# A change to a kernel

A Trainium2 kernel in raw Bass. Each change is traced through the code before it is run; then its result is given, and at the end why.

## The inputs

From the reference program:

~~~python
kernel_name = 'mk_adj_ffn_d1_adj_r2_9b5b9e'
~~~

The reference program's inputs, by name, type and shape:

~~~text
x: float32 [64, 128, 256]
adj: float32 [128, 128]
L0_gnn_w3_w: float32 [256, 512]
L0_gnn_w3_b: float32 [256]
L0_gnn_u3_w: float32 [256, 256]
L0_gnn_u3_b: float32 [256]
L0_gnn_w4_w: float32 [256, 512]
L0_gnn_w4_b: float32 [256]
L0_gnn_w5_w: float32 [256, 512]
L0_gnn_w5_b: float32 [256]
L0_gnn_u5_w: float32 [256, 256]
L0_gnn_u5_b: float32 [256]
L0_ffn_W_fc1: float32 [512, 256]
L0_ffn_b_fc1: float32 [512]
L0_ffn_W_in: float32 [2048, 512]
L0_ffn_conv_w: float32 [1024, 4]
L0_ffn_conv_b: float32 [1024]
L0_ffn_W_xproj: float32 [64, 1024]
L0_ffn_W_dt: float32 [1024, 32]
L0_ffn_b_dt: float32 [1024]
L0_ffn_A_log: float32 [1024, 16]
L0_ffn_D: float32 [1024]
L0_ffn_W_out: float32 [512, 1024]
L0_ffn_W_fc2: float32 [256, 512]
L0_ffn_b_fc2: float32 [256]
~~~

## The kernel

This version passes the check below. Parts that the changes do not touch are left out, as marked.

~~~python
from collections import namedtuple
from contextlib import ExitStack
import concourse.bass as bass
from concourse import mybir
F32 = mybir.dt.float32
BF16 = mybir.dt.bfloat16
ALU = mybir.AluOpType
ACT = mybir.ActivationFunctionType
P = 128
B, L, D = 64, 128, 256
DM, DI, NS, DR = 512, 1024, 16, 32
TAPS = 4
GB = 2
G = B // GB
W = GB * L
F = D // P
M4 = DM // P
C = DI // P
Q = 4
NQ = NS // Q
STEPS = C * NQ
ROUNDS = 3
EPS = 1e-5
CAP = 30.0
GU = 2 + 5 * ROUNDS
PU_X, PU_DT, PU_B, PU_C = C, C + 1, C + 1 + C // 2, C + 1 + C // 2 + NS // 2
PU = PU_C + NS // 2
AT_T0, AT_ROUND, ROUND_STEPS = 2, 3, 8
AT_X1, AT_NORM2, AT_TX = 27, 29, 30
AT_U = 4
AT_X = AT_U + C + 3
AT_DT = AT_X + 2
AT_MIN = AT_DT + C // 2 + 1
AT_EXP, AT_MAX, AT_DU0 = AT_MIN + 1, AT_MIN + 3, AT_MIN + 4
AT_C = STEPS - 1
AT_B = AT_C - NQ
AT_SAVE = 8
AT_GATE7, AT_OUT, AT_ADD = 2, 3, 5
COLS = {}
_n = 0
for _name, _width in (("w3b", F), ("u3b", F), ("w4b", F), ("w5b", F), ("u5b", F), ("bfc1", M4),
# ... lines 42 to 44 left out
NCOLS = _n
Group = namedtuple("Group", "n half par")
def stage_group(j, h, lag):
    par = (h - lag) % 2
    g = Group(2 * j + (h - lag), j + (h - lag - par) // 2, par)
    return None if isinstance(g.n, int) and not 0 <= g.n < G else g
def bodies(eng, body):
    def one(j, h):
        body(*(stage_group(j, h, lag) for lag in range(4)))
    for i in range(4):
        one(i // 2, i % 2)
    with eng.Fori(2, G // 2) as j:
        one(j, 0)
        one(j, 1)
    for i in range(G, G + 3):
        one(i // 2, i % 2)
def wait(eng, sem, value):
    if not isinstance(value, int) or value > 0:
        eng.wait_ge(sem, value)
def build(nc, x, adjT, w3T, w4T, w5T, u3T, u5T, fc1, winT, wxT, wdtT, wout, fc2T, bfc2, cols, out):
    ctx = ExitStack()
    with ctx:
        def sb(name, shape, dt=F32):
            return ctx.enter_context(nc.sbuf_tensor(name, shape, dt))
        def ps(name, shape, dt=F32):
            return ctx.enter_context(nc.psum_tensor(name, shape, dt))
        def sem(name):
            return ctx.enter_context(nc.semaphore(name))
        adj_sb = sb("adj_sb", [P, L])
        w3s = sb("w3s", [P, F, D])
        w43 = sb("w43", [P, F, D])
        w5s = sb("w5s", [P, F, D])
        u3 = sb("u3", [P, F, D])
        u5h = sb("u5h", [P, F, D])
# ... lines 79 to 81 left out
        wf = sb("wf", [P, C, D])
        sel = sb("sel", [96, 2 * NS, P], BF16)
        ident = sb("ident", [P, P])
        par = sb("par", [P, NCOLS])
# ... lines 86 to 97 left out
        h_tok = sb("h_tok", [P, GB, D])
        hT = sb("hT", [P, F, W])
        a_sb = sb("a_sb", [P, F, W])
        tz = sb("tz", [P, F, W])
        tr = sb("tr", [P, F, W])
        hv = sb("hv", [P, F, W])
        x1 = sb("x1", [P, GB, D])
        x1b = sb("x1b", [P, 2, GB, D])
        xnT = sb("xnT", [P, F, W])
# ... lines 107 to 112 left out
        sz2 = sb("sz2", [P, 2, C, W])
        delta = sb("delta", [P, 2, C, W])
        sp = sb("sp", [P, C, W])
# ... lines 116 to 125 left out
        yp = ps("yp", [P, 2, 2, W])
        gb = ps("gb", [P, 2, W])
# ... lines 128 to 144 left out
        rstd_done = sem("rstd_done")
        normed = sem("normed")
        gnn_mm = sem("gnn_mm")
        gnn_read = sem("gnn_read")
# ... lines 149 to 153 left out
        proj_mm = sem("proj_mm")
        proj_read = sem("proj_read")
        conv_step = sem("conv_step")
        uth_done = sem("uth_done")
        u2_done = sem("u2_done")
# ... lines 159 to 167 left out
        delta_done = sem("delta_done")
# ... lines 169 to 175 left out
        summed = sem("summed")
        y_read = sem("y_read")
        y_gated = sem("y_gated")
        out_mm = sem("out_mm")
        out_added = sem("out_added")
        block = ctx.enter_context(nc.Block())
        LOADS = [(adj_sb[:, :], adjT), (par[:, :], cols),
# ... lines 183 to 194 left out
        N_LOAD = 16 * len(LOADS)
        N_CONST = 7
        N_PREP = 16
        N_WIN = F * (2 * DI // 512)
        N_WF = C // 2
        N_FUSED = N_WIN + N_WF + 1
        def col(name, i=0, n=1):
            a = COLS[name][0] + i
            return par[:, a:a + n]
# ... lines 204 to 206 left out
        def _(sp_eng):
            for dst, src in LOADS:
                sp_eng.dma_start(dst, src).then_inc(s_load, 16)
            def body(gn, pr, sc, tl):
                if gn:
                    wait(sp_eng, gnn_read, GU * gn.n - 2 * GU + GU - 1)
                    sp_eng.dma_start(xin[:, gn.par, :, :], x_v[gn.n]).then_inc(x_landed[gn.par], 16)
                if tl:
                    wait(sp_eng, out_added, tl.n + 1)
                    sp_eng.dma_start(out_v[tl.n], x1b[:, tl.par, :, :]).then_inc(out_stored, 16)
            bodies(sp_eng, body)
            sp_eng.wait_ge(out_stored, 16 * G)
        @block.tensor
        def _(pe):
# ... lines 221 to 250 left out
            pe.wait_ge(s_kept, N_FUSED)
            pe.wait_ge(s_const, N_CONST)
            pe.wait_ge(s_prep, N_PREP)
            def gates(pairs, first):
                for fo in range(F):
                    for i, (w, t) in enumerate(pairs):
                        for fi in range(F):
                            last = mm(gb[:, fo, :], w[:, fi, fo * P:(fo + 1) * P], t[:, fi, :],
                                      start=(first and fo == 0 and i == 0 and fi == 0),
                                      stop=(i == len(pairs) - 1 and fi == F - 1), skip_group_check=True)
                return last
            def gnn(g, n):
                def bank(use):
                    wait(pe, gnn_read, GU * g.n + use)
                if n == AT_T0:
                    pe.wait_ge(normed, 2 * g.n + 1)
                    bank(0)
                    for b in range(GB):
                        for f in range(F):
                            last = nc.tensor.transpose(gb[:, f, b * L:(b + 1) * L],
                                                       h_tok[:, b, f * P:(f + 1) * P], ident[:, :])
                    last.then_inc(gnn_mm, 1)
                k, at = divmod(n - AT_ROUND, ROUND_STEPS)
                if 0 <= k < ROUNDS:
                    if at == 0:
                        bank(1 + 5 * k)
                        for f in range(F):
                            for b in range(GB):
                                last = mm(gb[:, f, b * L:(b + 1) * L], h_tok[:, b, f * P:(f + 1) * P],
                                          adj_sb[:, :], start=True, stop=True, skip_group_check=True)
                        last.then_inc(gnn_mm, 1)
                    if at == 1:
                        bank(2 + 5 * k)
                        gates([(w3s, a_sb), (u3, hT)], True).then_inc(gnn_mm, 1)
                    if at == 2:
                        bank(3 + 5 * k)
                        gates([(w43, a_sb)], False).then_inc(gnn_mm, 1)
                    if at == 4:
                        bank(4 + 5 * k)
                        pe.wait_ge(rh_done, ROUNDS * g.n + k + 1)
                        gates([(w5s, a_sb), (u5h, tr)], True).then_inc(gnn_mm, 1)
                    if at == 7:
                        bank(5 + 5 * k)
                        pe.wait_ge(h_new, ROUNDS * g.n + k + 1)
                        gt = gb[:, :, :].rearrange("p a w -> p (a w)")
                        for b in range(GB):
                            for f in range(F):
                                last = nc.tensor.transpose(gt[:, b * D + f * P:b * D + (f + 1) * P],
                                                           hT[:, f, b * L:(b + 1) * L], ident[:, :])
                        last.then_inc(gnn_mm, 1)
                if n == AT_TX:
                    pe.wait_ge(normed, 2 * g.n + 2)
                    bank(GU - 1)
                    for b in range(GB):
                        for f in range(F):
                            last = nc.tensor.transpose(gb[:, f, b * L:(b + 1) * L],
                                                       h_tok[:, b, f * P:(f + 1) * P], ident[:, :])
                    last.then_inc(gnn_mm, 1)
            def proj_bank(g, use):
                wait(pe, proj_read, PU * g.n + use)
            def proj(g, n):
                p, z = divmod(n - AT_U, 2)
                if 0 <= p < C // 2:
                    if n == AT_U:
                        pe.wait_ge(gnn_read, GU * g.n + GU)
                    proj_bank(g, 2 * p + z)
                    for i in range(2):
                        e = (z * C + 2 * p + i) * P
                        for f in range(F):
                            last = mm(pb[:, i, :], win[:, f, e:e + P], xnT[:, f, :],
                                      start=(i == 0 and f == 0), stop=(f == F - 1), skip_group_check=True)
                    last.then_inc(proj_mm, 1)
                if n == AT_X:
                    pe.wait_ge(u2_done, C // 2 * g.n + C // 2)
                    proj_bank(g, PU_X)
                    for c in range(C):
                        last = mm(pb[0:2 * NS + DR, 0, :], wx[:, c, :], u2[:, g.par, c, :],
                                  start=(c == 0), stop=(c == C - 1))
                    last.then_inc(proj_mm, 1)
                p = n - AT_DT
                if 0 <= p < C // 2:
                    pe.wait_ge(dt_done, g.n + 1)
                    proj_bank(g, PU_DT + p)
                    for i in range(2):
                        c = 2 * p + i
                        last = mm(pb[:, i, :], wdt[:, c * P:(c + 1) * P], dt_sb[:, :],
                                  start=(i == 0), stop=True, skip_group_check=True)
                    last.then_inc(proj_mm, 1)
# ... lines 339 to 344 left out
            def rows(sc, pr, n, r):
                if pr and AT_B <= n < AT_C:
                    if n == AT_B and r == 0:
                        pe.wait_ge(split_done, pr.n + 1)
                    spread(pr, PU_B, 0, n - AT_B, r)
                if pr and n == AT_C:
                    spread(pr, PU_C, NS, 0, r)
                if sc and n < NQ - 1:
                    spread(sc, PU_C, NS, n + 1, r)
            def state_sum(g, m):
                c, q = divmod(m, NQ)
                if q == 0:
                    wait(pe, y_read, C * g.n + c - 1)
                    if c == 1:
                        wait(pe, out_added, g.n)
                src = hs if m % 2 else hc
                pe.wait_ge(hc_odd if m % 2 else hc_even, STEPS // 2 * g.n + m // 2 + 1)
                for s in range(Q):
                    last = mm(yp[:, c % 2, 0, :], ident[:, :], src[:, m // 2 % 2, s, :],
                              start=(q == 0 and s == 0), stop=(q == NQ - 1 and s == Q - 1))
                last.then_inc(summed, 1)
            def body(gn, pr, sc, tl):
                for n in range(STEPS):
                    rows(sc, pr, n, 0)
                    if n < 2 and tl:
                        state_sum(tl, STEPS - 2 + n)
                    if n >= 2 and sc:
                        state_sum(sc, n - 2)
                    rows(sc, pr, n, 1)
                    if gn:
                        gnn(gn, n)
                    if pr:
                        proj(pr, n)
                    if n == AT_OUT and tl:
                        pe.wait_ge(y_gated, C * tl.n + C)
                        for b in range(GB):
                            for c in range(C):
                                last = mm(yp[:, 1, b, :], sz2[:, tl.par, c, b * L:(b + 1) * L], wf[:, c, :],
                                          start=(b == 0 and c == 0), stop=(c == C - 1), skip_group_check=True)
                        last.then_inc(out_mm, 1)
            bodies(pe, body)
        @block.scalar
        def _(act):
# ... lines 388 to 406 left out
            def gnn(g, n):
                def filled(use):
                    act.wait_ge(gnn_mm, GU * g.n + use + 1)
                def gate(dst, bias, scale):
                    for fo in range(F):
                        last = fn(dst[:, fo, :], gb[:, fo, :], ACT.Tanh, bias=bias[:, fo:fo + 1], scale=scale)
                    last.then_inc(gnn_read, 1)
                if n == AT_T0:
                    filled(0)
                    fn(hT[:, :, :], gb[:, :, :], ACT.Copy).then_inc(gnn_read, 1)
                k, at = divmod(n - AT_ROUND, ROUND_STEPS)
                if 0 <= k < ROUNDS:
                    if at == 0:
                        filled(1 + 5 * k)
                        fn(a_sb[:, :, :], gb[:, :, :], ACT.Copy).then_inc(gnn_read, 1)
                    if at == 1:
                        filled(2 + 5 * k)
                        gate(tz, bz, 0.5)
                    if at == 2:
                        filled(3 + 5 * k)
                        gate(tr, br, 0.5)
                    if at == 4:
                        filled(4 + 5 * k)
                        gate(hv, bv, 1.0)
                    if at == 7 and k < ROUNDS - 1:
                        filled(5 + 5 * k)
                        fn(h_tok[:, :, :].rearrange("p b d -> p (b d)"),
                           gb[:, :, :].rearrange("p a w -> p (a w)"), ACT.Copy).then_inc(gnn_read, 1)
                if n == AT_TX:
                    filled(GU - 1)
                    fn(xnT[:, :, :], gb[:, :, :], ACT.Copy).then_inc(gnn_read, 1)
            def filled(g, use):
                act.wait_ge(proj_mm, PU * g.n + use + 1)
            def proj(g, n):
                p, odd = divmod(n - AT_U - 1, 2)
                if 0 <= p < C // 2 and not odd:
                    s = p % 2
                    wait(act, u2_done, C // 2 * g.n + p - 1)
                    filled(g, 2 * p)
                    for i in range(2):
                        c = 2 * p + i
                        fn(upad[:, s, i, :, TAPS - 1:TAPS - 1 + L],
                           pb[:, i, :].rearrange("p (b l) -> p b l", b=GB), ACT.Identity, bias=cu[:, c:c + 1])
                        last = fn(cv[:, s, i, :], pb[:, i, :], ACT.Identity, bias=wcu[:, c:c + 1],
                                  scale=col("convw", c * TAPS + TAPS - 1))
                    last.then_inc(proj_read, 1)
                if 0 <= p < C // 2 and odd:
                    wait(act, sz_done, C // 2 * g.n + p)
                    filled(g, 2 * p + 1)
                    for i in range(2):
                        c = 2 * p + i
                        last = fn(zb[:, i, :], pb[:, i, :], ACT.Identity, bias=cu[:, C + c:C + c + 1])
                    last.then_inc(proj_read, 1)
                    act.wait_ge(proj_read, PU * g.n + 2 * p + 2)
                    fn(zth[:, :, :], zb[:, :, :], ACT.Tanh, scale=0.5).then_inc(zth_done, 1)
                p, odd = divmod(n - AT_U - 3, 2)
                if 0 <= p < C // 2 and not odd:
                    act.wait_ge(conv_step, 3 * C * g.n + 6 * p + 6)
                    wait(act, u2_done, C // 2 * g.n + p)
                    fn(uth[:, :, :], cv[:, p % 2, :, :], ACT.Tanh, scale=0.5).then_inc(uth_done, 1)
                if n == AT_X + 1:
                    filled(g, PU_X)
                    fn(dt_sb[:, :], pb[2 * NS:2 * NS + DR, 0, :], ACT.Copy).then_inc(dt_done, 1)
                    fn(split[0:2 * NS, :], pb[0:2 * NS, 0, :], ACT.Copy).then_inc(hi_done, 1)
                if n == AT_X + 2:
                    act.wait_ge(proj_read, PU * g.n + PU_X + 1)
                    fn(split[2 * NS:4 * NS, :], rest[:, :], ACT.Copy)
                    fn(mid[:, :], rest[:, :], ACT.Copy).then_inc(mid_done, 1)
                p = n - AT_DT - 1
                if 0 <= p < C // 2:
                    filled(g, PU_DT + p)
                    for i in range(2):
                        c = 2 * p + i
                        last = fn(delta[:, g.par, c, :], pb[:, i, :], ACT.Identity, bias=col("bdt", c))
                    last.then_inc(proj_read, 1)
                if n == AT_EXP:
                    act.wait_ge(sp_min, g.n + 1)
                    fn(sp[:, :, :], sp[:, :, :], ACT.Exp).then_inc(sp_exp, 1)
                    act.wait_ge(sp_exp, g.n + 1)
                    fn(sp[:, :, :], sp[:, :, :], ACT.Ln, bias=1.0).then_inc(sp_ln, 1)
            def rows(sc, pr, n, r):
                if pr and AT_B <= n < AT_C:
                    q = n - AT_B
                    if r == 0:
                        wait(act, dbu_done, STEPS * pr.n - NQ + q + 1)
                    keep(pr, PU_B, 0, q, r)
                if pr and n == AT_C:
                    c_rows(pr, 0, r)
                if sc and n < NQ - 1:
                    c_rows(sc, n + 1, r)
# ... lines 497 to 503 left out
                fn(bc[:, which, s:s + 2, :], pb[:, :, :], ACT.Copy).then_inc(proj_read, 1)
            def decay(g, n):
                c, q = divmod(n, NQ)
                if n == 0:
                    act.wait_ge(delta_done, g.n + 1)
                if n % 2:
                    wait(act, scanned, STEPS * g.n + n - 1)
                else:
                    wait(act, dA_free, STEPS // 2 * g.n + n // 2)
                src = delta[:, g.par, c, :].rearrange("p (b l) -> p b l", b=GB)[:, :, 1:L]
                for i in range(Q):
                    last = fn(dA[:, n % 2, i, :, 1:L], src, ACT.Exp, scale=col("alog", c * NS + Q * q + i))
                last.then_inc(dA_done, 1)
            def body(gn, pr, sc, tl):
                for n in range(STEPS):
                    if n:
                        rows(sc, pr, n - 1, 1)
                    elif sc:
                        c_rows(sc, 0, 1)
                    if gn and n:
                        gnn(gn, n - 1)
                    if sc and n < STEPS - 1:
                        decay(sc, n + 1)
                    if pr and n == STEPS - 1:
                        decay(pr, 0)
                    if pr:
                        proj(pr, n)
                    rows(sc, pr, n, 0)
            bodies(act, body)
        @block.vector
        def _(dve):
# ... lines 535 to 574 left out
            def normalise(dst, src):
                for b in range(GB):
                    last = nc.vector.tensor_scalar(dst[:, b, :], src[:, b, :], mv[:, b, 0:1], rstd[:, b:b + 1],
                                                   ALU.subtract, ALU.mult)
                last.then_inc(normed, 1)
            def gnn(g, n):
                if n == 0:
                    dve.wait_ge(x_landed[g.par], 16 * g.half + 16)
                    norm_stats(xin[:, g.par, :, :], 2 * g.n + 1)
                if n == AT_T0:
                    dve.wait_ge(rstd_done, 2 * g.n + 1)
                    wait(dve, gnn_read, GU * g.n)
                    normalise(h_tok, xin[:, g.par, :, :])
                k, at = divmod(n - AT_ROUND, ROUND_STEPS)
                if 0 <= k < ROUNDS:
                    if at == 3:
                        dve.wait_ge(gnn_read, GU * g.n + 4 + 5 * k)
                        stt(tr[:, :, :], tr[:, :, :], 1.0, hT[:, :, :], ALU.add, ALU.mult).then_inc(rh_done, 1)
                    if at == 6:
                        dve.wait_ge(diff_done, ROUNDS * g.n + k + 1)
                        stt(hv[:, :, :], tz[:, :, :], 1.0, hv[:, :, :], ALU.add, ALU.mult).then_inc(gated, 1)
                        dve.wait_ge(gated, ROUNDS * g.n + k + 1)
                        stt(hT[:, :, :], hv[:, :, :], 0.5, hT[:, :, :], ALU.mult, ALU.add).then_inc(h_new, 1)
                if n == AT_X1:
                    dve.wait_ge(gnn_mm, GU * g.n + GU - 1)
                    wait(dve, x1_saved, g.n)
                    tt(x1[:, :, :].rearrange("p b d -> p (b d)"), gb[:, :, :].rearrange("p a w -> p (a w)"),
                       xin[:, g.par, :, :].rearrange("p b d -> p (b d)"), ALU.add).then_inc(gnn_read, 1)
                    dve.wait_ge(gnn_read, GU * g.n + GU - 1)
                    norm_stats(x1, 2 * g.n + 2)
                if n == AT_NORM2:
                    dve.wait_ge(rstd_done, 2 * g.n + 2)
                    normalise(h_tok, x1)
            def proj(g, n):
                p, odd = divmod(n - AT_U - 2, 2)
                if 0 <= p < C // 2 and not odd:
                    s = p % 2
                    dve.wait_ge(proj_read, PU * g.n + 2 * p + 1)
                    for k in range(TAPS - 1):
                        for i in range(2):
                            c = 2 * p + i
                            if k:
                                dve.wait_ge(conv_step, 3 * C * g.n + 6 * p + 2 * k - 1 + i)
                            acc = cv[:, s, i, :].rearrange("p (b l) -> p b l", b=GB)
                            stt(acc, upad[:, s, i, :, k:k + L], col("convw", c * TAPS + k), acc,
                                ALU.mult, ALU.add).then_inc(conv_step, 1)
                p, odd = divmod(n - AT_U - 3, 2)
                if 0 <= p < C // 2 and not odd:
                    dve.wait_ge(zth_done, C // 2 * g.n + p + 1)
                    if p == 0:
                        wait(dve, out_mm, g.n - 1)
                    stt(sz2[:, g.par, 2 * p:2 * p + 2, :], zth[:, :, :], 1.0, zb[:, :, :], ALU.add, ALU.mult)\
                        .then_inc(sz_done, 1)
                if 0 <= p < C // 2 and odd:
                    dve.wait_ge(uth_done, C // 2 * g.n + p + 1)
                    stt(u2[:, g.par, 2 * p:2 * p + 2, :], uth[:, :, :], 1.0, cv[:, p % 2, :, :],
                        ALU.add, ALU.mult).then_inc(u2_done, 1)
                if n == AT_X + 2:
                    dve.wait_ge(hi_done, g.n + 1)
                    tt(rest[:, :], pb[0:2 * NS, 0, :], split[0:2 * NS, :], ALU.subtract).then_inc(proj_read, 1)
                if n == AT_X + 3:
                    dve.wait_ge(mid_done, g.n + 1)
                    tt(split[4 * NS:6 * NS, :], rest[:, :], mid[:, :], ALU.subtract).then_inc(split_done, 1)
                if n == AT_MIN:
                    dve.wait_ge(proj_read, PU * g.n + PU_B)
                    nc.vector.tensor_scalar(sp[:, :, :], delta[:, g.par, :, :], CAP, None, ALU.min)\
                        .then_inc(sp_min, 1)
                if n == AT_MAX:
                    dve.wait_ge(sp_ln, g.n + 1)
                    tt(delta[:, g.par, :, :], delta[:, g.par, :, :], sp[:, :, :], ALU.max).then_inc(delta_done, 1)
                if n == AT_DU0:
                    dve.wait_ge(delta_done, g.n + 1)
                    wait(dve, dbu_done, STEPS * g.n - NQ)
                    input_scale(g, 0)
            def input_scale(g, c):
                tt(du[:, c % 2, :], delta[:, g.par, c, :], u2[:, g.par, c, :], ALU.mult).then_inc(du_done, 1)
# ... lines 651 to 661 left out
            def times_c(g, n):
                c, q = divmod(n, NQ)
                dve.wait_ge(scanned, STEPS * g.n + n + 1)
                if c == 0:
                    dve.wait_ge(proj_read, PU * g.n + PU_C + Q // 2 * (q + 1))
                wait(dve, summed, STEPS * g.n + n - 3)
                tt(hc[:, n // 2 % 2, :, :].rearrange("p s w -> p (s w)"),
                   dA[:, 0, :, :, :].rearrange("p s b l -> p (s b l)"),
                   bc[:, 1, Q * q:Q * q + Q, :].rearrange("p s w -> p (s w)"), ALU.mult).then_inc(hc_even, 1)
# ... lines 671 to 673 left out
                    .then_inc(dA_free, 1)
            def gate_y(g, c):
                dve.wait_ge(summed, STEPS * g.n + NQ * (c + 1))
                y = u2[:, g.par, c, :]
                stt(y, y, col("dskip", c), yp[:, c % 2, 0, :], ALU.mult, ALU.add)\
                    .then_inc(y_read, 1)
                dve.wait_ge(y_read, C * g.n + c + 1)
                tt(sz2[:, g.par, c, :], y, sz2[:, g.par, c, :], ALU.mult).then_inc(y_gated, 1)
            def body(gn, pr, sc, tl):
                for n in range(STEPS):
                    if sc:
                        scan(sc, n)
                    if gn:
                        gnn(gn, n)
                    if sc and n % 2 == 0:
                        times_c(sc, n)
                    if sc and n % NQ == 1 and n // NQ < C - 1:
                        c = n // NQ + 1
                        if c >= 2:
                            dve.wait_ge(dbu_done, STEPS * sc.n + NQ * (c - 1))
                        input_scale(sc, c)
                    if sc and n >= NQ + 3 and n % NQ == 3:
                        gate_y(sc, n // NQ - 1)
                    if tl and n == AT_GATE7:
                        gate_y(tl, C - 1)
                    if tl and n == AT_ADD:
                        dve.wait_ge(out_mm, tl.n + 1)
                        dve.wait_ge(x1_saved, tl.n + 1)
                        res = x1b[:, tl.par, :, :]
                        tt(res, yp[:, 1, :, :], res, ALU.add).then_inc(out_added, 1)
                    if sc and n % 2 == 0:
                        first_zeros(sc, n)
                    if pr:
                        proj(pr, n)
            bodies(dve, body)
        @block.gpsimd
        def _(pool):
# ... lines 711 to 728 left out
            def gnn(g, n):
                if n == 1:
                    rstd_of(2 * g.n + 1)
                k, at = divmod(n - AT_ROUND, ROUND_STEPS)
                if 0 <= k < ROUNDS and at == 5:
                    pool.wait_ge(gnn_read, GU * g.n + 5 + 5 * k)
                    tt(hv[:, :, :], hv[:, :, :], hT[:, :, :], ALU.subtract).then_inc(diff_done, 1)
                if n == AT_X1 + 1:
                    rstd_of(2 * g.n + 2)
# ... lines 738 to 746 left out
            def times_c(g, n):
                c, q = divmod(n, NQ)
                pool.wait_ge(scanned, STEPS * g.n + n + 1)
                if c == 0:
                    pool.wait_ge(proj_read, PU * g.n + PU_C + Q // 2 * (q + 1))
                h = hs[:, n // 2 % 2, :, :]
                tt(h, h, bc[:, 1, Q * q:Q * q + Q, :], ALU.mult).then_inc(hc_odd, 1)
            def body(gn, pr, sc, tl):
                for n in range(STEPS):
                    if gn:
                        gnn(gn, n)
                    if sc and n < STEPS - 1:
                        input_rows(sc, n + 1)
                    if pr and n == STEPS - 1:
                        input_rows(pr, 0)
                    if tl and n == 0:
                        times_c(tl, STEPS - 1)
                    if sc and n and n % 2 == 0:
                        times_c(sc, n - 1)
                    if pr and n == AT_SAVE:
                        pool.wait_ge(gnn_read, GU * pr.n + GU - 1)
                        wait(pool, out_stored, 16 * pr.n - 16)
                        tt(x1b[:, pr.par, :, :], x1[:, :, :],
                           bfc2_sb[:, :].unsqueeze(1).to_broadcast([P, GB, D]), ALU.add).then_inc(x1_saved, 1)
            bodies(pool, body)
def kernel(**inputs):
# ... lines 773 to 796 left out
    args = [nc.dram_tensor(f"in_{k}", v.shape, mybir.dt.from_np(v.dtype), kind="ExternalInput").ap()
            for k, v in arrays.items()]
    args.append(nc.dram_tensor("out_0", (B, L, D), F32, kind="ExternalOutput").ap())
# ... lines 800 to 803 left out
~~~

## The check

Each version is built for the chip and then run in the instruction-level simulator with its race detector on. The run must end, and the outputs must be finite and agree with the reference within bounds. A version can fail by a data race, a semaphore race, a deadlock, NaN or inf, wrong values, a read of memory that it has not written, or a refusal by the build. The simulator fills memory that was never written with NaN and refuses most reads of bytes that still belong to an earlier tile.

## Change 1, to the kernel above

~~~diff
--- before.py
+++ after.py
@@ -23,19 +23,28 @@
 EPS = 1e-5
 CAP = 30.0
 GU = 2 + 5 * ROUNDS
-PU_X, PU_DT, PU_B, PU_C = C, C + 1, C + 1 + C // 2, C + 1 + C // 2 + NS // 2
-PU = PU_C + NS // 2
-AT_T0, AT_ROUND, ROUND_STEPS = 2, 3, 8
-AT_X1, AT_NORM2, AT_TX = 27, 29, 30
-AT_U = 4
-AT_X = AT_U + C + 3
-AT_DT = AT_X + 2
-AT_MIN = AT_DT + C // 2 + 1
-AT_EXP, AT_MAX, AT_DU0 = AT_MIN + 1, AT_MIN + 3, AT_MIN + 4
+AT_T0, AT_ROUND, ROUND_STEPS = 2, 3, 9
+AT_A, AT_ZG, AT_RG, AT_HV, AT_RH, AT_DIFF, AT_T = 0, (1, 2), 3, (4, 5), 5, 7, 8
+AT_X1 = AT_ROUND + ROUNDS * ROUND_STEPS
+AT_U = (6, 8, 10, 12)
+AT_Z = (9, 11, 24, 26)
+AT_X = (18, 19)
+AT_DT = (20, 21, 22, 23)
+AT_MIN, AT_EXP, AT_LN, AT_MAX, AT_DU0 = 24, 25, 26, (28, 29), 29
 AT_C = STEPS - 1
 AT_B = AT_C - NQ
-AT_SAVE = 8
-AT_GATE7, AT_OUT, AT_ADD = 2, 3, 5
+AT_SAVE = 14
+AT_GATE7 = 2
+PE_AHEAD = ()
+ACT_AHEAD = ()
+AT_OUT = tuple(range(2, 2 + 2 * NQ))
+AT_ADD = (NQ + 3, 2 * NQ + 3)
+PROJ_ORDER = sorted(AT_U + AT_Z + AT_X[:1] + AT_DT)
+PU_U, PU_Z, PU_DT = ([PROJ_ORDER.index(n) for n in at] for at in (AT_U, AT_Z, AT_DT))
+PU_X = PROJ_ORDER.index(AT_X[0])
+PU_B = len(PROJ_ORDER)
+PU_C = PU_B + NS // 2
+PU = PU_C + NS // 2
 COLS = {}
 _n = 0
 for _name, _width in (("w3b", F), ("u3b", F), ("w4b", F), ("w5b", F), ("u5b", F), ("bfc1", M4),
@@ -212,7 +221,7 @@
                     wait(sp_eng, gnn_read, GU * gn.n - 2 * GU + GU - 1)
                     sp_eng.dma_start(xin[:, gn.par, :, :], x_v[gn.n]).then_inc(x_landed[gn.par], 16)
                 if tl:
-                    wait(sp_eng, out_added, tl.n + 1)
+                    wait(sp_eng, out_added, GB * (tl.n + 1))
                     sp_eng.dma_start(out_v[tl.n], x1b[:, tl.par, :, :]).then_inc(out_stored, 16)
             bodies(sp_eng, body)
             sp_eng.wait_ge(out_stored, 16 * G)
@@ -251,13 +260,13 @@
             pe.wait_ge(s_kept, N_FUSED)
             pe.wait_ge(s_const, N_CONST)
             pe.wait_ge(s_prep, N_PREP)
-            def gates(pairs, first):
+            def gates(pairs, first, final=True):
                 for fo in range(F):
                     for i, (w, t) in enumerate(pairs):
                         for fi in range(F):
                             last = mm(gb[:, fo, :], w[:, fi, fo * P:(fo + 1) * P], t[:, fi, :],
                                       start=(first and fo == 0 and i == 0 and fi == 0),
-                                      stop=(i == len(pairs) - 1 and fi == F - 1), skip_group_check=True)
+                                      stop=(final and i == len(pairs) - 1 and fi == F - 1), skip_group_check=True)
                 return last
             def gnn(g, n):
                 def bank(use):
@@ -272,24 +281,28 @@
                     last.then_inc(gnn_mm, 1)
                 k, at = divmod(n - AT_ROUND, ROUND_STEPS)
                 if 0 <= k < ROUNDS:
-                    if at == 0:
+                    if at == AT_A:
                         bank(1 + 5 * k)
                         for f in range(F):
                             for b in range(GB):
                                 last = mm(gb[:, f, b * L:(b + 1) * L], h_tok[:, b, f * P:(f + 1) * P],
                                           adj_sb[:, :], start=True, stop=True, skip_group_check=True)
                         last.then_inc(gnn_mm, 1)
-                    if at == 1:
+                    if at == AT_ZG[0]:
                         bank(2 + 5 * k)
-                        gates([(w3s, a_sb), (u3, hT)], True).then_inc(gnn_mm, 1)
-                    if at == 2:
+                        gates([(w3s, a_sb)], True, False)
+                    if at == AT_ZG[1]:
+                        gates([(u3, hT)], False).then_inc(gnn_mm, 1)
+                    if at == AT_RG:
                         bank(3 + 5 * k)
                         gates([(w43, a_sb)], False).then_inc(gnn_mm, 1)
-                    if at == 4:
+                    if at == AT_HV[0]:
                         bank(4 + 5 * k)
+                        gates([(w5s, a_sb)], True, False)
+                    if at == AT_HV[1]:
                         pe.wait_ge(rh_done, ROUNDS * g.n + k + 1)
-                        gates([(w5s, a_sb), (u5h, tr)], True).then_inc(gnn_mm, 1)
-                    if at == 7:
+                        gates([(u5h, tr)], False).then_inc(gnn_mm, 1)
+                    if at == AT_T:
                         bank(5 + 5 * k)
                         pe.wait_ge(h_new, ROUNDS * g.n + k + 1)
                         gt = gb[:, :, :].rearrange("p a w -> p (a w)")
@@ -298,39 +311,42 @@
                                 last = nc.tensor.transpose(gt[:, b * D + f * P:b * D + (f + 1) * P],
                                                            hT[:, f, b * L:(b + 1) * L], ident[:, :])
                         last.then_inc(gnn_mm, 1)
-                if n == AT_TX:
-                    pe.wait_ge(normed, 2 * g.n + 2)
-                    bank(GU - 1)
-                    for b in range(GB):
-                        for f in range(F):
-                            last = nc.tensor.transpose(gb[:, f, b * L:(b + 1) * L],
-                                                       h_tok[:, b, f * P:(f + 1) * P], ident[:, :])
-                    last.then_inc(gnn_mm, 1)
+            def norm2_turned(g):
+                pe.wait_ge(normed, 2 * g.n + 2)
+                pe.wait_ge(gnn_read, GU * g.n + GU - 1)
+                for b in range(GB):
+                    for f in range(F):
+                        last = nc.tensor.transpose(gb[:, f, b * L:(b + 1) * L],
+                                                   h_tok[:, b, f * P:(f + 1) * P], ident[:, :])
+                last.then_inc(gnn_mm, 1)
             def proj_bank(g, use):
                 wait(pe, proj_read, PU * g.n + use)
             def proj(g, n):
-                p, z = divmod(n - AT_U, 2)
-                if 0 <= p < C // 2:
-                    if n == AT_U:
+                if n in AT_U or n in AT_Z:
+                    if n == AT_U[0]:
                         pe.wait_ge(gnn_read, GU * g.n + GU)
-                    proj_bank(g, 2 * p + z)
+                    proj_bank(g, PROJ_ORDER.index(n))
+                    first = 2 * AT_U.index(n) if n in AT_U else C + 2 * AT_Z.index(n)
                     for i in range(2):
-                        e = (z * C + 2 * p + i) * P
+                        e = (first + i) * P
                         for f in range(F):
                             last = mm(pb[:, i, :], win[:, f, e:e + P], xnT[:, f, :],
                                       start=(i == 0 and f == 0), stop=(f == F - 1), skip_group_check=True)
                     last.then_inc(proj_mm, 1)
-                if n == AT_X:
-                    pe.wait_ge(u2_done, C // 2 * g.n + C // 2)
-                    proj_bank(g, PU_X)
-                    for c in range(C):
+                if n in AT_X:
+                    half = AT_X.index(n)
+                    pe.wait_ge(u2_done, C // 2 * g.n + C // 4 * (half + 1))
+                    if half == 0:
+                        proj_bank(g, PU_X)
+                    for c in range(half * C // 2, (half + 1) * C // 2):
                         last = mm(pb[0:2 * NS + DR, 0, :], wx[:, c, :], u2[:, g.par, c, :],
                                   start=(c == 0), stop=(c == C - 1))
-                    last.then_inc(proj_mm, 1)
-                p = n - AT_DT
-                if 0 <= p < C // 2:
+                    if half:
+                        last.then_inc(proj_mm, 1)
+                if n in AT_DT:
                     pe.wait_ge(dt_done, g.n + 1)
-                    proj_bank(g, PU_DT + p)
+                    p = AT_DT.index(n)
+                    proj_bank(g, PU_DT[p])
                     for i in range(2):
                         c = 2 * p + i
                         last = mm(pb[:, i, :], wdt[:, c * P:(c + 1) * P], dt_sb[:, :],
@@ -355,33 +371,48 @@
                 c, q = divmod(m, NQ)
                 if q == 0:
                     wait(pe, y_read, C * g.n + c - 1)
-                    if c == 1:
-                        wait(pe, out_added, g.n)
+                    if GB <= c < 2 * GB:
+                        wait(pe, out_added, GB * g.n - 2 * GB + c + 1)
                 src = hs if m % 2 else hc
                 pe.wait_ge(hc_odd if m % 2 else hc_even, STEPS // 2 * g.n + m // 2 + 1)
                 for s in range(Q):
                     last = mm(yp[:, c % 2, 0, :], ident[:, :], src[:, m // 2 % 2, s, :],
                               start=(q == 0 and s == 0), stop=(q == NQ - 1 and s == Q - 1))
                 last.then_inc(summed, 1)
+            def sums(sc, tl, n):
+                if n < 2 and tl:
+                    state_sum(tl, STEPS - 2 + n)
+                if n >= 2 and sc:
+                    state_sum(sc, n - 2)
+            def out_part(g, part, alone):
+                b, c0 = divmod(part * GB * C // len(AT_OUT), C)
+                if alone and c0 == 0 and b == 0:
+                    pe.wait_ge(y_read, C * g.n + C - 1)
+                if alone and c0 == 0 and b == 1:
+                    pe.wait_ge(y_read, C * g.n + C)
+                for c in range(c0, c0 + GB * C // len(AT_OUT)):
+                    if b == 0:
+                        pe.wait_ge(y_gated, C * g.n + c + 1)
+                    last = mm(yp[:, b, 1, :], sz2[:, g.par, c, b * L:(b + 1) * L], wf[:, c, :],
+                              start=(alone and c == 0), stop=(c == C - 1), skip_group_check=True)
+                if c == C - 1:
+                    last.then_inc(out_mm, 1)
             def body(gn, pr, sc, tl):
                 for n in range(STEPS):
                     rows(sc, pr, n, 0)
-                    if n < 2 and tl:
-                        state_sum(tl, STEPS - 2 + n)
-                    if n >= 2 and sc:
-                        state_sum(sc, n - 2)
+                    if n not in PE_AHEAD:
+                        sums(sc, tl, n)
                     rows(sc, pr, n, 1)
+                    if pr and n == 0:
+                        norm2_turned(pr)
                     if gn:
                         gnn(gn, n)
                     if pr:
                         proj(pr, n)
-                    if n == AT_OUT and tl:
-                        pe.wait_ge(y_gated, C * tl.n + C)
-                        for b in range(GB):
-                            for c in range(C):
-                                last = mm(yp[:, 1, b, :], sz2[:, tl.par, c, b * L:(b + 1) * L], wf[:, c, :],
-                                          start=(b == 0 and c == 0), stop=(c == C - 1), skip_group_check=True)
-                        last.then_inc(out_mm, 1)
+                    if n in PE_AHEAD:
+                        sums(sc, tl, n)
+                    if tl and n in AT_OUT:
+                        out_part(tl, AT_OUT.index(n), not sc)
             bodies(pe, body)
         @block.scalar
         def _(act):
@@ -416,33 +447,33 @@
                     fn(hT[:, :, :], gb[:, :, :], ACT.Copy).then_inc(gnn_read, 1)
                 k, at = divmod(n - AT_ROUND, ROUND_STEPS)
                 if 0 <= k < ROUNDS:
-                    if at == 0:
+                    if at == AT_A:
                         filled(1 + 5 * k)
                         fn(a_sb[:, :, :], gb[:, :, :], ACT.Copy).then_inc(gnn_read, 1)
-                    if at == 1:
+                    if at == AT_ZG[1]:
                         filled(2 + 5 * k)
                         gate(tz, bz, 0.5)
-                    if at == 2:
+                    if at == AT_RG:
                         filled(3 + 5 * k)
                         gate(tr, br, 0.5)
-                    if at == 4:
+                    if at == AT_HV[1]:
                         filled(4 + 5 * k)
                         gate(hv, bv, 1.0)
-                    if at == 7 and k < ROUNDS - 1:
+                    if at == AT_T and k < ROUNDS - 1:
                         filled(5 + 5 * k)
                         fn(h_tok[:, :, :].rearrange("p b d -> p (b d)"),
                            gb[:, :, :].rearrange("p a w -> p (a w)"), ACT.Copy).then_inc(gnn_read, 1)
-                if n == AT_TX:
-                    filled(GU - 1)
-                    fn(xnT[:, :, :], gb[:, :, :], ACT.Copy).then_inc(gnn_read, 1)
+            def norm2_kept(g):
+                act.wait_ge(gnn_mm, GU * g.n + GU)
+                fn(xnT[:, :, :], gb[:, :, :], ACT.Copy).then_inc(gnn_read, 1)
             def filled(g, use):
                 act.wait_ge(proj_mm, PU * g.n + use + 1)
             def proj(g, n):
-                p, odd = divmod(n - AT_U - 1, 2)
-                if 0 <= p < C // 2 and not odd:
+                if n - 1 in AT_U:
+                    p = AT_U.index(n - 1)
                     s = p % 2
                     wait(act, u2_done, C // 2 * g.n + p - 1)
-                    filled(g, 2 * p)
+                    filled(g, PU_U[p])
                     for i in range(2):
                         c = 2 * p + i
                         fn(upad[:, s, i, :, TAPS - 1:TAPS - 1 + L],
@@ -450,31 +481,32 @@
                         last = fn(cv[:, s, i, :], pb[:, i, :], ACT.Identity, bias=wcu[:, c:c + 1],
                                   scale=col("convw", c * TAPS + TAPS - 1))
                     last.then_inc(proj_read, 1)
-                if 0 <= p < C // 2 and odd:
+                if n - 1 in AT_Z:
+                    p = AT_Z.index(n - 1)
                     wait(act, sz_done, C // 2 * g.n + p)
-                    filled(g, 2 * p + 1)
+                    filled(g, PU_Z[p])
                     for i in range(2):
                         c = 2 * p + i
                         last = fn(zb[:, i, :], pb[:, i, :], ACT.Identity, bias=cu[:, C + c:C + c + 1])
                     last.then_inc(proj_read, 1)
-                    act.wait_ge(proj_read, PU * g.n + 2 * p + 2)
+                    act.wait_ge(proj_read, PU * g.n + PU_Z[p] + 1)
                     fn(zth[:, :, :], zb[:, :, :], ACT.Tanh, scale=0.5).then_inc(zth_done, 1)
-                p, odd = divmod(n - AT_U - 3, 2)
-                if 0 <= p < C // 2 and not odd:
+                if n - 3 in AT_U:
+                    p = AT_U.index(n - 3)
                     act.wait_ge(conv_step, 3 * C * g.n + 6 * p + 6)
                     wait(act, u2_done, C // 2 * g.n + p)
                     fn(uth[:, :, :], cv[:, p % 2, :, :], ACT.Tanh, scale=0.5).then_inc(uth_done, 1)
-                if n == AT_X + 1:
+                if n == AT_X[1] + 1:
                     filled(g, PU_X)
                     fn(dt_sb[:, :], pb[2 * NS:2 * NS + DR, 0, :], ACT.Copy).then_inc(dt_done, 1)
                     fn(split[0:2 * NS, :], pb[0:2 * NS, 0, :], ACT.Copy).then_inc(hi_done, 1)
-                if n == AT_X + 2:
+                if n == AT_X[1] + 2:
                     act.wait_ge(proj_read, PU * g.n + PU_X + 1)
                     fn(split[2 * NS:4 * NS, :], rest[:, :], ACT.Copy)
                     fn(mid[:, :], rest[:, :], ACT.Copy).then_inc(mid_done, 1)
-                p = n - AT_DT - 1
-                if 0 <= p < C // 2:
-                    filled(g, PU_DT + p)
+                if n - 1 in AT_DT:
+                    p = AT_DT.index(n - 1)
+                    filled(g, PU_DT[p])
                     for i in range(2):
                         c = 2 * p + i
                         last = fn(delta[:, g.par, c, :], pb[:, i, :], ACT.Identity, bias=col("bdt", c))
@@ -482,6 +514,7 @@
                 if n == AT_EXP:
                     act.wait_ge(sp_min, g.n + 1)
                     fn(sp[:, :, :], sp[:, :, :], ACT.Exp).then_inc(sp_exp, 1)
+                if n == AT_LN:
                     act.wait_ge(sp_exp, g.n + 1)
                     fn(sp[:, :, :], sp[:, :, :], ACT.Ln, bias=1.0).then_inc(sp_ln, 1)
             def rows(sc, pr, n, r):
@@ -504,8 +537,8 @@
                 fn(bc[:, which, s:s + 2, :], pb[:, :, :], ACT.Copy).then_inc(proj_read, 1)
             def decay(g, n):
                 c, q = divmod(n, NQ)
-                if n == 0:
-                    act.wait_ge(delta_done, g.n + 1)
+                if n % (STEPS // 2) == 0:
+                    act.wait_ge(delta_done, 2 * g.n + 2 * n // STEPS + 1)
                 if n % 2:
                     wait(act, scanned, STEPS * g.n + n - 1)
                 else:
@@ -514,20 +547,27 @@
                 for i in range(Q):
                     last = fn(dA[:, n % 2, i, :, 1:L], src, ACT.Exp, scale=col("alog", c * NS + Q * q + i))
                 last.then_inc(dA_done, 1)
+            def next_decay(sc, pr, n):
+                if sc and n < STEPS - 1:
+                    decay(sc, n + 1)
+                if pr and n == STEPS - 1:
+                    decay(pr, 0)
             def body(gn, pr, sc, tl):
                 for n in range(STEPS):
                     if n:
                         rows(sc, pr, n - 1, 1)
                     elif sc:
                         c_rows(sc, 0, 1)
+                    if n not in ACT_AHEAD:
+                        next_decay(sc, pr, n)
+                    if pr and n == 1:
+                        norm2_kept(pr)
                     if gn and n:
                         gnn(gn, n - 1)
-                    if sc and n < STEPS - 1:
-                        decay(sc, n + 1)
-                    if pr and n == STEPS - 1:
-                        decay(pr, 0)
                     if pr:
                         proj(pr, n)
+                    if n in ACT_AHEAD:
+                        next_decay(sc, pr, n)
                     rows(sc, pr, n, 0)
             bodies(act, body)
         @block.vector
@@ -587,10 +627,10 @@
                     normalise(h_tok, xin[:, g.par, :, :])
                 k, at = divmod(n - AT_ROUND, ROUND_STEPS)
                 if 0 <= k < ROUNDS:
-                    if at == 3:
+                    if at == AT_RH:
                         dve.wait_ge(gnn_read, GU * g.n + 4 + 5 * k)
                         stt(tr[:, :, :], tr[:, :, :], 1.0, hT[:, :, :], ALU.add, ALU.mult).then_inc(rh_done, 1)
-                    if at == 6:
+                    if at == AT_T:
                         dve.wait_ge(diff_done, ROUNDS * g.n + k + 1)
                         stt(hv[:, :, :], tz[:, :, :], 1.0, hv[:, :, :], ALU.add, ALU.mult).then_inc(gated, 1)
                         dve.wait_ge(gated, ROUNDS * g.n + k + 1)
@@ -602,14 +642,11 @@
                        xin[:, g.par, :, :].rearrange("p b d -> p (b d)"), ALU.add).then_inc(gnn_read, 1)
                     dve.wait_ge(gnn_read, GU * g.n + GU - 1)
                     norm_stats(x1, 2 * g.n + 2)
-                if n == AT_NORM2:
-                    dve.wait_ge(rstd_done, 2 * g.n + 2)
-                    normalise(h_tok, x1)
             def proj(g, n):
-                p, odd = divmod(n - AT_U - 2, 2)
-                if 0 <= p < C // 2 and not odd:
+                if n - 2 in AT_U:
+                    p = AT_U.index(n - 2)
                     s = p % 2
-                    dve.wait_ge(proj_read, PU * g.n + 2 * p + 1)
+                    dve.wait_ge(proj_read, PU * g.n + PU_U[p] + 1)
                     for k in range(TAPS - 1):
                         for i in range(2):
                             c = 2 * p + i
@@ -618,32 +655,36 @@
                             acc = cv[:, s, i, :].rearrange("p (b l) -> p b l", b=GB)
                             stt(acc, upad[:, s, i, :, k:k + L], col("convw", c * TAPS + k), acc,
                                 ALU.mult, ALU.add).then_inc(conv_step, 1)
-                p, odd = divmod(n - AT_U - 3, 2)
-                if 0 <= p < C // 2 and not odd:
+                if n - 2 in AT_Z:
+                    p = AT_Z.index(n - 2)
                     dve.wait_ge(zth_done, C // 2 * g.n + p + 1)
                     if p == 0:
-                        wait(dve, out_mm, g.n - 1)
+                        wait(dve, out_mm, GB * (g.n - 1))
                     stt(sz2[:, g.par, 2 * p:2 * p + 2, :], zth[:, :, :], 1.0, zb[:, :, :], ALU.add, ALU.mult)\
                         .then_inc(sz_done, 1)
-                if 0 <= p < C // 2 and odd:
+                if n - 4 in AT_U:
+                    p = AT_U.index(n - 4)
                     dve.wait_ge(uth_done, C // 2 * g.n + p + 1)
                     stt(u2[:, g.par, 2 * p:2 * p + 2, :], uth[:, :, :], 1.0, cv[:, p % 2, :, :],
                         ALU.add, ALU.mult).then_inc(u2_done, 1)
-                if n == AT_X + 2:
+                if n == AT_X[1] + 2:
                     dve.wait_ge(hi_done, g.n + 1)
                     tt(rest[:, :], pb[0:2 * NS, 0, :], split[0:2 * NS, :], ALU.subtract).then_inc(proj_read, 1)
-                if n == AT_X + 3:
+                if n == AT_X[1] + 3:
                     dve.wait_ge(mid_done, g.n + 1)
                     tt(split[4 * NS:6 * NS, :], rest[:, :], mid[:, :], ALU.subtract).then_inc(split_done, 1)
                 if n == AT_MIN:
-                    dve.wait_ge(proj_read, PU * g.n + PU_B)
+                    dve.wait_ge(proj_read, PU * g.n + PU_DT[-1] + 1)
                     nc.vector.tensor_scalar(sp[:, :, :], delta[:, g.par, :, :], CAP, None, ALU.min)\
                         .then_inc(sp_min, 1)
-                if n == AT_MAX:
+                if n in AT_MAX:
+                    half = AT_MAX.index(n)
                     dve.wait_ge(sp_ln, g.n + 1)
-                    tt(delta[:, g.par, :, :], delta[:, g.par, :, :], sp[:, :, :], ALU.max).then_inc(delta_done, 1)
+                    cs = slice(half * C // 2, (half + 1) * C // 2)
+                    tt(delta[:, g.par, cs, :], delta[:, g.par, cs, :], sp[:, cs, :], ALU.max)\
+                        .then_inc(delta_done, 1)
                 if n == AT_DU0:
-                    dve.wait_ge(delta_done, g.n + 1)
+                    dve.wait_ge(delta_done, 2 * g.n + 1)
                     wait(dve, dbu_done, STEPS * g.n - NQ)
                     input_scale(g, 0)
             def input_scale(g, c):
@@ -683,12 +724,17 @@
                 for n in range(STEPS):
                     if sc:
                         scan(sc, n)
+                    if pr and n == 0:
+                        dve.wait_ge(rstd_done, 2 * pr.n + 2)
+                        normalise(h_tok, x1)
                     if gn:
                         gnn(gn, n)
                     if sc and n % 2 == 0:
                         times_c(sc, n)
                     if sc and n % NQ == 1 and n // NQ < C - 1:
                         c = n // NQ + 1
+                        if c == C // 2:
+                            dve.wait_ge(delta_done, 2 * sc.n + 2)
                         if c >= 2:
                             dve.wait_ge(dbu_done, STEPS * sc.n + NQ * (c - 1))
                         input_scale(sc, c)
@@ -696,11 +742,12 @@
                         gate_y(sc, n // NQ - 1)
                     if tl and n == AT_GATE7:
                         gate_y(tl, C - 1)
-                    if tl and n == AT_ADD:
-                        dve.wait_ge(out_mm, tl.n + 1)
+                    if tl and n in AT_ADD:
+                        b = AT_ADD.index(n)
+                        dve.wait_ge(out_mm, GB * tl.n + b + 1)
                         dve.wait_ge(x1_saved, tl.n + 1)
-                        res = x1b[:, tl.par, :, :]
-                        tt(res, yp[:, 1, :, :], res, ALU.add).then_inc(out_added, 1)
+                        res = x1b[:, tl.par, b, :]
+                        tt(res, yp[:, b, 1, :], res, ALU.add).then_inc(out_added, 1)
                     if sc and n % 2 == 0:
                         first_zeros(sc, n)
                     if pr:
@@ -730,7 +777,7 @@
                 if n == 1:
                     rstd_of(2 * g.n + 1)
                 k, at = divmod(n - AT_ROUND, ROUND_STEPS)
-                if 0 <= k < ROUNDS and at == 5:
+                if 0 <= k < ROUNDS and at == AT_DIFF:
                     pool.wait_ge(gnn_read, GU * g.n + 5 + 5 * k)
                     tt(hv[:, :, :], hv[:, :, :], hT[:, :, :], ALU.subtract).then_inc(diff_done, 1)
                 if n == AT_X1 + 1:
@@ -753,8 +800,6 @@
                 tt(h, h, bc[:, 1, Q * q:Q * q + Q, :], ALU.mult).then_inc(hc_odd, 1)
             def body(gn, pr, sc, tl):
                 for n in range(STEPS):
-                    if gn:
-                        gnn(gn, n)
                     if sc and n < STEPS - 1:
                         input_rows(sc, n + 1)
                     if pr and n == STEPS - 1:
@@ -763,6 +808,8 @@
                         times_c(tl, STEPS - 1)
                     if sc and n and n % 2 == 0:
                         times_c(sc, n - 1)
+                    if gn:
+                        gnn(gn, n)
                     if pr and n == AT_SAVE:
                         pool.wait_ge(gnn_read, GU * pr.n + GU - 1)
                         wait(pool, out_stored, 16 * pr.n - 16)
~~~

### Trace

1. The hunks in order.
 - Constants: new schedule tuples. `PROJ_ORDER` replaces the old projection numbering, and `AT_SAVE` becomes 14.
 - SP: `out_added` now counts `GB` per group.
 - PE `gates`: gains `final`. The z and hv gates on `gb` are split over two steps.
 - PE `norm2_turned`: the `AT_TX` transposes move to n=0 of `pr`.
 - PE `proj`: new order on `pb`, and the X product is split in two.
 - PE `state_sum`/`out_part`: the output moves from `yp[:, 1, b, :]` to `yp[:, b, 1, :]` in eight parts, with new `out_added`, `y_read`, `y_gated` and `out_mm` counts.
 - ACT: renumbered reads, `norm2_kept` at n=1, decay placed earlier, `AT_LN` separate, `delta_done` counted in halves.
 - DVE: second normalise at n=0, `delta` max in halves, two output adds.
 - Pool: `gnn` after `times_c`, save at 14.

2. Projection numbers. Sorted, the steps are 6,8,9,10,11,12,18,20,21,22,23,24,26, which is 13 uses. `PU_U`=[0,1,3,5], `PU_Z`=[2,4,11,12], `PU_X`=6, `PU_DT`=[7..10], `PU_B`=13, `PU_C`=21, `PU`=29. The totals match the old ones, so the unseen B and C row helpers keep their counts.

3. Conv slots. U p=2 at ACT 11 waits `u2_done` 4g+1, which comes from DVE 10 (`n - 4 in AT_U`, p=0). That step in turn needs uth p=0 on ACT 9, fed by DVE 8. Z p=1 on ACT 12 waits `sz_done` 4g+1 from DVE 11. Z p=3 on ACT 27 waits 4g+3 from DVE 26. Each wait points to earlier work.

4. X and DT. `u2_done` 4g+2 and 4g+4 guard the halves at PE 18 and 19, and no printed user takes `pb` between them. PE 20 needs `proj_read` 29g+7, given by DVE 21. DVE 21 needs `hi_done` from ACT 20. Does DVE 21 need PE 20's projection? `times_c(20)` asks for `summed` 32g+17 (m=16, PE 18), and `gate_y` at 19 asks for 16. There is no printed cycle; the waits inside `scan` are left out.

5. Delta halves. `decay` at n=0 waits 2g+1 and at n=16 waits 2g+2. `input_scale` for c=4 at n=13 waits 2g+2, and c=0 waits 2g+1. `AT_MIN` waits 29g+11, after the last DT read. These counts close.

6. GNN split. The first `gates([(w5s, a_sb)], True, False)` clears the `gb` bits once and sets both fo halves. The second call adds to them after `rh_done`. `bank(4 + 5 * k)` protects the r read. For z, `bank(2 + 5 * k)` also proves `a_sb` copied, and ACT reads only after the increment at `AT_ZG[1]`.

7. Second norm. `AT_X1`=30, so the sixteenth `gnn_read` falls there. DVE at n=0 of the next body waits `rstd_done` 2pr+2 from Pool 31, PE turns after `normed` 2pr+2 and `gnn_read` 17pr+16, and ACT 1 makes 17pr+17. The next group's `normalise` at n=2 waits `gnn_read` 17g, so `h_tok` is free, and T0's `bank(0)` needs the same count. `xnT` was last read by Z at PE 26, which ACT saw through `filled` at 27. `norm_stats` is left out; it is issued after the normalise on DVE.

8. Pool order. `diff_done` for k=2 now follows `input_rows(sc, 29)` and `times_c(sc, 27)` in iteration 28. DVE 29 runs `scan` first, then waits `diff_done`, and PE 29 waits `h_new`. The printed waits point backwards. The save at 14 waits `out_stored` 16(pr-1), and the adds of `tl` are at DVE 7 and 11, so the store can finish.

9. Output accumulation bits. `AT_OUT` is 2..9: parts 0..3 give b=0, c=0..7 at n=2..5, and parts 4..7 give b=1 at n=6..9. `yp` is 4096 bytes, two banks, with first index the bank. `state_sum(sc, 0)` at n=2 has `start` and clears bank 0; `out_part` without start then overwrites its own half. At n=6, m=4 does so for bank 1. The PSUM page of the Trainium skill says a first matmul clears the whole bank's bits and leaves data, so the numbers are right. The next clears are m=8 and m=12.

10. Reuse. m=8 (c=2) waits `out_added` 2g-1, exactly tl's b=0 add; m=12 waits 2g, its b=1 add. With `alone`, `y_read` 8g+7 and 8g+8 clear the bank's last reader before each start. `sz2` reuse waits `out_mm` 2(g-1), both halves of group g-2.

11. Does anything separate the DVE reads of `yp` from the output matmuls in the same bank? At PE n=5 the order is `state_sum(sc, 3)` with `last.then_inc(summed, 1)`, giving 32g+4, then `gnn`, `proj`, and only then `out_part` part 3, writing `yp[:, 0, 1, :]` for c=6,7. DVE at n=7 runs `gate_y(sc, 0)`: it waits `summed` 32g+4 and reads `yp[:, 0, 0, :]`, bank 0. The `out_mm` wait comes afterwards, in the `AT_ADD` branch.

12. Other edges into that read: `times_c(6)` waits `summed` 32g+3. `dA_done` for n=7 comes from ACT 6, where `next_decay` precedes `gnn(gn, 5)`, so ACT has seen PE only up to its n=3 gnn work. DVE `gnn` at n=3..7 waits for nothing, and DVE `proj` starts at 8. `y_gated` points from DVE to PE and is met at DVE 2. The waits of `scan` and Pool's `input_rows` are left out. No printed edge orders part 3 before the gate read.

13. The bytes are disjoint, but the bank and all quadrants are the same. The PSUM page of the Trainium skill states that a TensorE write with a VectorE read in one bank and quadrant collides even at disjoint columns. The earlier code waited `y_gated` for all C first and held c=1 for `out_added`, which kept such pairs apart. The same gap recurs for bank 1: m=7 at PE 9 gives `summed` 32g+8, part 7 follows, and `gate_y(sc, 1)` at DVE 11 reads before its `out_mm` wait.

14. Could timing hide it? Scan 7 presumably needs Pool's rows for step 7, issued in iteration 6, two steps after the `hc_odd` product that feeds m=3. PE would usually be past part 3 by then. That is distance, not order; a detector that looks only at real overlap might stay silent.

15. Weighing: slots, counts and accumulation bits close, and no printed cycle appears. The one open place is the DVE gate read against the trailing output matmuls in its `yp` bank, first possible when `sc` and `tl` are both live. The forecast is a PSUM bank conflict that nothing orders, held with moderate confidence because the overlap itself is unlikely in time.

Verdict before the run: it fails with a data race (chance of passing: 44 in 100).

### Result

The version failed with a data race.

~~~text
PsumBankConflict: PSUM bank conflict (core 0): DVE READ(yp) and the earlier PE WRITE(yp) both use PSUM bank 4, partitions 0-31, and nothing orders them: the earlier instruction is PE instruction #732 and engine DVE is only synchronized with PE instructions through #726.
Prior Instruction I-1084 :  PE Matmult wait:S[y_gated]>=8 out=[dt.float32@yp_set+256:[[1024, 128], [1, 256]]] in=[dt.float32@wf_set+1792:[[2048, 128], [1, 256]], dt.float32@sz2_set+1792:[[4096, 128], [1, 128]]] start_tensor_calc=False stop_tensor_calc=True tile_size=(128, 128) tile_position=(0, 0)  update:S[out_mm]++1
Current Instruction I-6212 : DVE TensorScalarPtr wait:S[summed]>=36 out=[dt.float32@u2_set+2048:[[4096, 128], [1, 256]]] in=[dt.float32@u2_set+2048:[[4096, 128], [1, 256]], dt.float32@par_set+190:[[198, 128], [1, 1]], dt.float32@yp_set:[[1024, 128], [1, 256]]] op0=AluOpType.mult reverse0=False op1=AluOpType.add reverse1=False apply_transpose=False is_tensor_scalar_addr=False is_scalar_tensor_tensor=True is_tensor_tensor_scan=False negate_second_output=False  update:S[y_read]++1
~~~

## Trying a fix

Steps 11 to 13 found this. `summed>=36` is `gate_y(sc, 0)` of group 1; `y_gated>=8` marks part 3 of group 0. DVE knows PE only through #726, while that matmul is #732. The existing `AT_ADD` waits at 7 and 11 must precede both gate reads, covering bank 1 too.

~~~diff
--- before.py
+++ after.py
@@ -739,6 +739,4 @@
                             dve.wait_ge(dbu_done, STEPS * sc.n + NQ * (c - 1))
                         input_scale(sc, c)
-                    if sc and n >= NQ + 3 and n % NQ == 3:
-                        gate_y(sc, n // NQ - 1)
                     if tl and n == AT_GATE7:
                         gate_y(tl, C - 1)
@@ -749,4 +747,6 @@
                         res = x1b[:, tl.par, b, :]
                         tt(res, yp[:, b, 1, :], res, ALU.add).then_inc(out_added, 1)
+                    if sc and n >= NQ + 3 and n % NQ == 3:
+                        gate_y(sc, n // NQ - 1)
                     if sc and n % 2 == 0:
                         first_zeros(sc, n)
~~~

The waits for `out_mm` 2·tl.n+1 and 2·tl.n+2 now precede the gate reads of banks 0 and 1. Parts 3 and 7 need only earlier gates, so neither wait needs the read it delays. Later sums in each bank still wait for `y_read` and `out_added`. No count changes. The remaining risk is a later fault that the first steady body's early stop hid, or a cycle through the left-out `scan`. Chance of passing: 85 in 100.

The patched version passed the check.

The pass confirms the reorder in this check; it was not run on a chip. It cures the fault: at DVE 7 and 11 the `out_mm` waits precede the gate reads of both banks. The gate reads now also follow the adds; moving the waits alone would leave the adds in place. "Later sums in each bank still wait for `y_read` and `out_added`" is too wide: only c=2 and c=3 wait for `out_added`.

## Why change 1 failed

The deciding rule is on the Trainium skill's PSUM page: two engines in one bank and quadrant need order, even at disjoint columns. In the first kernel the output used only the second bank, and DVE took its `out_mm` wait at n=5, ahead of `gate_y(sc, 1)` at n=11. On a chip an actual overlap raises `PSUM_COLLISION` and can corrupt the read.

The trace in hindsight. The forecast was right, and by the right cause. Steps 11 to 13 decided it: they name the exact pair and the late `out_mm` wait.

Step 14 guessed: "a detector that looks only at real overlap might stay silent". The message shows that missing order is what is refused ("nothing orders them"), so this doubt should not have lowered the chance of failure. Step 12 left open the waits of `scan` and `input_rows`; the message shows that they add no edge reaching the named matmul.

The second place in step 13, bank 1 with `gate_y(sc, 1)`, was not reached by the failing run. The patched version orders it by the `AT_ADD` wait at n=11, now taken before the gate.

To carry over. When an accumulation is moved into a PSUM bank that another engine reads or writes, check that every such access is ordered against every matmul into the same bank and quadrants, and not only against the matmuls that write the columns it touches.
